# Rescheduling the attention phase: a new slot table for the shared PSUM work units, and a new position for the pivot-row and rotation reads on the Vector engine

A Trainium2 kernel in raw Bass, reviewed for correctness before it was run.

## The reference

~~~python
import numpy as np
import jax
import jax.numpy as jnp
def _softmax(x, axis=-1):
    return jax.nn.softmax(x, axis=axis)
def _gelu(x):
    return jax.nn.gelu(x, approximate=True)
def _silu(x):
    return jax.nn.silu(x)
def _sigmoid(x):
    return jax.nn.sigmoid(x)
def _layernorm(x, axis=-1, eps=1e-05):
    m = jnp.mean(x, axis=axis, keepdims=True)
    v = jnp.var(x, axis=axis, keepdims=True)
    return (x - m) / jnp.sqrt(v + eps)
def _scatter_add(tgt, idx, src, axis=0):
    return tgt.at[idx].add(src)
def _segment_sum(src, seg, n):
    return jax.ops.segment_sum(src, seg, n)
kernel_name = 'mk_cond_seq_d2_seqx_r2_1871d7'
def setup_inputs(seed: int=0):
    np.random.seed(seed)
    _w = jnp.asarray
    def _rec_inputs():
        import jax
        import jax.numpy as jnp
        _rk = jax.random.key(seed)
        x = 1.648e-05 + 1 * jax.random.normal(jax.random.fold_in(_rk, 1), (8, 512, 576), jnp.float32)
        _lenS = 512 - jax.random.randint(jax.random.fold_in(_rk, 7), (8,), 0, max(1, 512 // 4) + 1, jnp.int32)
        _lenS2 = 512 - jax.random.randint(jax.random.fold_in(_rk, 8), (8,), 0, max(1, 512 // 4) + 1, jnp.int32)
        cond_1152 = 0.00914911 + 1.00357 * jax.random.normal(jax.random.fold_in(_rk, 11), (8, 576), jnp.float32)
        return (x, cond_1152)
    x, cond_1152 = _rec_inputs()
    def _L0_cond_setup():
        import jax, jax.numpy as jnp
        import numpy as np
        B, L, C = (8, 512, 576)
        H = 16
        D = C // H
        FF = int(C * 4.0)
        EPS = 1e-06
        def _layernorm(x):
            mu = jnp.mean(x, axis=-1, keepdims=True)
            var = jnp.mean(jnp.square(x - mu), axis=-1, keepdims=True)
            return (x - mu) * jax.lax.rsqrt(var + EPS)
        def _modulate(x, shift, scale):
            return x * (1.0 + scale) + shift
        def _attention(h, W_qkv, b_qkv, W_proj, b_proj):
            b, l, c = h.shape
            qkv = h @ W_qkv + b_qkv
            qkv = qkv.reshape(b, l, 3, H, D)
            q, k, v = (qkv[:, :, 0], qkv[:, :, 1], qkv[:, :, 2])
            scale = D ** (-0.5)
            scores = jnp.einsum('blhd,bmhd->bhlm', q * scale, k)
            attn = jax.nn.softmax(scores, axis=-1)
            o = jnp.einsum('bhlm,bmhd->blhd', attn, v).reshape(b, l, c)
            return o @ W_proj + b_proj
        key = jax.random.key(seed)
        ks = jax.random.split(key, 12)
        s = 0.02
        return {'x': jax.random.normal(ks[0], (B, L, C), jnp.float32), 'c': jax.random.normal(ks[1], (B, 1, C), jnp.float32), 'W_qkv': jax.random.normal(ks[2], (C, 3 * C), jnp.float32) * s, 'b_qkv': jnp.zeros((3 * C,), jnp.float32), 'W_proj': jax.random.normal(ks[3], (C, C), jnp.float32) * s, 'b_proj': jnp.zeros((C,), jnp.float32), 'W_fc1': jax.random.normal(ks[4], (C, FF), jnp.float32) * s, 'b_fc1': jnp.zeros((FF,), jnp.float32), 'W_fc2': jax.random.normal(ks[5], (FF, C), jnp.float32) * s, 'b_fc2': jnp.zeros((C,), jnp.float32), 'W_ada': jax.random.normal(ks[6], (C, 6 * C), jnp.float32) * s, 'b_ada': jnp.zeros((6 * C,), jnp.float32)}
    _L0_cond_all = _L0_cond_setup()
    _L0_cond_in = {k: v for k, v in _L0_cond_all.items() if k in ('W_qkv', 'b_qkv', 'W_proj', 'b_proj', 'W_fc1', 'b_fc1', 'W_fc2', 'b_fc2', 'W_ada', 'b_ada')}
    del _L0_cond_all
    def _L1_cond_setup():
        import jax, jax.numpy as jnp
        import numpy as np
        from jax.scipy.linalg import expm
        N, D, COND_DIM = (576, 64, 576)
        B, T = (16, 512)
        def _rotation(cond, W, b):
            v = jax.nn.silu(cond) @ W.T + b
            iu, ju = jnp.triu_indices(D, k=1)
            A = jnp.zeros((cond.shape[0], D, D), dtype=v.dtype)
            A = A.at[:, iu, ju].set(v).at[:, ju, iu].set(-v)
            return expm(A)
        key = jax.random.key(seed)
        k1, k2, k3, k4, k5 = jax.random.split(key, 5)
        x = jax.random.normal(k1, (B, T, N), dtype=jnp.float32)
        cond = jax.random.normal(k2, (B, COND_DIM), dtype=jnp.float32)
        P = jax.random.normal(k3, (N, D), dtype=jnp.float32)
        n_skew = D * (D - 1) // 2
        bound = 1.0 / np.sqrt(COND_DIM)
        W = jax.random.uniform(k4, (n_skew, COND_DIM), minval=-bound, maxval=bound, dtype=jnp.float32)
        b = jax.random.uniform(k5, (n_skew,), minval=-bound, maxval=bound, dtype=jnp.float32)
        return {'x': x, 'cond': cond, 'P': P, 'W': W, 'b': b}
    _L1_cond_all = _L1_cond_setup()
    _L1_cond_in = {k: v for k, v in _L1_cond_all.items() if k in ('P', 'W', 'b')}
    del _L1_cond_all
    return {'x': x, 'cond_1152': cond_1152, 'L0_cond_W_qkv': _L0_cond_in['W_qkv'], 'L0_cond_b_qkv': _L0_cond_in['b_qkv'], 'L0_cond_W_proj': _L0_cond_in['W_proj'], 'L0_cond_b_proj': _L0_cond_in['b_proj'], 'L0_cond_W_fc1': _L0_cond_in['W_fc1'], 'L0_cond_b_fc1': _L0_cond_in['b_fc1'], 'L0_cond_W_fc2': _L0_cond_in['W_fc2'], 'L0_cond_b_fc2': _L0_cond_in['b_fc2'], 'L0_cond_W_ada': _L0_cond_in['W_ada'], 'L0_cond_b_ada': _L0_cond_in['b_ada'], 'L1_cond_P': _L1_cond_in['P'], 'L1_cond_W': _L1_cond_in['W'], 'L1_cond_b': _L1_cond_in['b']}
def reference(x, cond_1152, L0_cond_W_qkv, L0_cond_b_qkv, L0_cond_W_proj, L0_cond_b_proj, L0_cond_W_fc1, L0_cond_b_fc1, L0_cond_W_fc2, L0_cond_b_fc2, L0_cond_W_ada, L0_cond_b_ada, L1_cond_P, L1_cond_W, L1_cond_b):
    import jax
    import jax.numpy as jnp
    def _L0_cond_ref(x, c, W_qkv, b_qkv, W_proj, b_proj, W_fc1, b_fc1, W_fc2, b_fc2, W_ada, b_ada):
        import jax, jax.numpy as jnp
        import numpy as np
        B, L, C = (8, 512, 576)
        H = 16
        D = C // H
        FF = int(C * 4.0)
        EPS = 1e-06
        def _layernorm(x):
            mu = jnp.mean(x, axis=-1, keepdims=True)
            var = jnp.mean(jnp.square(x - mu), axis=-1, keepdims=True)
            return (x - mu) * jax.lax.rsqrt(var + EPS)
        def _modulate(x, shift, scale):
            return x * (1.0 + scale) + shift
        def _attention(h, W_qkv, b_qkv, W_proj, b_proj):
            b, l, c = h.shape
            qkv = h @ W_qkv + b_qkv
            qkv = qkv.reshape(b, l, 3, H, D)
            q, k, v = (qkv[:, :, 0], qkv[:, :, 1], qkv[:, :, 2])
            scale = D ** (-0.5)
            scores = jnp.einsum('blhd,bmhd->bhlm', q * scale, k)
            attn = jax.nn.softmax(scores, axis=-1)
            o = jnp.einsum('bhlm,bmhd->blhd', attn, v).reshape(b, l, c)
            return o @ W_proj + b_proj
        ada = jax.nn.silu(c) @ W_ada + b_ada
        shift_msa, scale_msa, gate_msa, shift_mlp, scale_mlp, gate_mlp = jnp.split(ada, 6, axis=-1)
        h = _modulate(_layernorm(x), shift_msa, scale_msa)
        x = x + gate_msa * _attention(h, W_qkv, b_qkv, W_proj, b_proj)
        h = _modulate(_layernorm(x), shift_mlp, scale_mlp)
        mlp = jax.nn.gelu(h @ W_fc1 + b_fc1, approximate=True) @ W_fc2 + b_fc2
        x = x + gate_mlp * mlp
        return x
    def _L1_cond_ref(x, cond, P, W, b):
        import jax, jax.numpy as jnp
        import numpy as np
        from jax.scipy.linalg import expm
        N, D, COND_DIM = (576, 64, 576)
        B, T = (16, 512)
        def _rotation(cond, W, b):
            v = jax.nn.silu(cond) @ W.T + b
            iu, ju = jnp.triu_indices(D, k=1)
            A = jnp.zeros((cond.shape[0], D, D), dtype=v.dtype)
            A = A.at[:, iu, ju].set(v).at[:, ju, iu].set(-v)
            return expm(A)
        U, _ = jnp.linalg.qr(P)
        R = _rotation(cond, W, b)
        z = jnp.einsum('btn,nd->btd', x, U)
        z_rot = jnp.einsum('btd,bde->bte', z, R)
        x_rot = x + jnp.einsum('btd,nd->btn', z_rot - z, U)
        return x_rot
    x = _L0_cond_ref(x, cond_1152[:, None, :], L0_cond_W_qkv, L0_cond_b_qkv, L0_cond_W_proj, L0_cond_b_proj, L0_cond_W_fc1, L0_cond_b_fc1, L0_cond_W_fc2, L0_cond_b_fc2, L0_cond_W_ada, L0_cond_b_ada)
    x = _L1_cond_ref(x, cond_1152, L1_cond_P, L1_cond_W, L1_cond_b)
    return x
_drawn_inputs = setup_inputs
def setup_inputs(seed=0):
    import zlib
    import numpy as np
    out = dict(_drawn_inputs(seed))
    spreads = {'L0_cond_b_qkv': (0.0, 0.594),
     'L0_cond_b_proj': (0.0, 0.1),
     'L0_cond_b_fc1': (0.0, 0.44),
     'L0_cond_b_fc2': (0.0, 0.273),
     'L0_cond_b_ada': (0.0, 0.1)}
    factors = {}
    for name, (base, spread) in spreads.items():
        noise = np.random.default_rng([zlib.crc32(name.encode()), seed]).standard_normal(out[name].shape)
        drawn = base * np.exp(spread * noise) if base else spread * noise
        out[name] = jnp.asarray(drawn.astype(out[name].dtype))
    for name, factor in factors.items():
        out[name] = (out[name] * factor).astype(out[name].dtype)
    return out
~~~

## The kernel before

This version passed the check below.

Parts that the change does not touch are left out, as marked.

~~~python
import concourse.bass as bass
import numpy as np
from concourse import mybir
from contextlib import ExitStack
BATCH, TOKENS, C = 8, 512, 576
HEADS = 16
HD = C // HEADS
FF = 4 * C
RANK = 64
PAR = 128
KT = 4
REM = C - KT * PAR
HALF = C // 2
TT = TOKENS // PAR
LN_EPS = 1e-6
SCALE = float(HD) ** -0.5
SQUARINGS = 16
TAYLOR = [1.0]
for _n in range(1, 13):
    TAYLOR.append(TAYLOR[-1] / _n)
W_PARTS, A_PARTS = 2 * KT + 1, 2 * KT + 2
PASSES = []
for _t in range(KT):
    PASSES += [(_t, _t, PAR), (_t, KT + _t, PAR), (KT + _t, _t, PAR)]
PASSES += [(2 * KT, 2 * KT, PAR), (2 * KT, 2 * KT + 1, REM)]
FULL_PASSES = [(_w, _a, PAR) for _w, _a, _ in PASSES]
QK_COLS = 2 * C
QK_TILES = QK_COLS // PAR
RING = 4
STACK = 3 * HD
MROW = STACK
def pieces(t):
    out = []
    col = t * PAR
    while col < (t + 1) * PAR:
        block, row = divmod(col, HD)
        n = min(HD - row, (t + 1) * PAR - col)
        out.append((block // 2, block % 2, row, n, col - t * PAR))
        col += n
    return out
MOVES = {(s, p): 0 for s in range(RING) for p in range(2)}
MOVES_AFTER = []
for _t in range(QK_TILES):
    for _h, _k, _r, _n, _p in pieces(_t):
        MOVES[_h % RING, _t % 2] += 3
    MOVES_AFTER.append(dict(MOVES))
def last_tile(h):
    return -(-2 * HD * (h + 1) // PAR) - 1
SLOTS = TT * HEADS
EARLY_QK = 3
FIRST_SLOT = [(0, ("v", 1, 0)), (2, ("v", 1, 1)), (4, ("qk", 3)), (6, ("v", 1, 2)), (7, ("tr", 0)), (9, ("p", 0, 0)),
              (11, ("p", 0, 1)), (11, ("tr", 1)), (12, ("qk", 4)), (14, ("p", 1, 0)), (15, ("qk", 5)), (17, ("p", 1, 1)),
              (19, ("tr", 2)), (20, ("v", 1, 3)), (21, ("p", 2, 0)), (22, ("p", 2, 1)), (23, ("tr", 3)), (24, ("qk", 6)),
              (26, ("p", 3, 0)), (28, ("p", 3, 1)), (31, ("qk", 7)), (36, ("qk", 8)), (41, ("ln", 0)), (42, ("ln", 1)),
              (43, ("ln", 2)), (44, ("ln", 3)), (45, ("ln", 4)), (48, ("qk", 0)), (50, ("v", 0, 0)), (52, ("qk", 1)),
              (54, ("v", 0, 1)), (57, ("v", 0, 2)), (59, ("qk", 2)), (61, ("v", 0, 3)), (10, ("rv", 0)), (18, ("rv", 1)), (30, ("rv", 2)), (56, ("rv", 3))]
RV = 4
BROADCAST_SLOT = {h: TT * h + 1 for h in range(HEADS)} | {0: 2, 10: 40, 11: 46}
FIRST_SLOT = sorted(FIRST_SLOT + [(_n, ("el", _h)) for _h, _n in BROADCAST_SLOT.items()], key=lambda at: (at[0], at[1][0] != "el"))
IN_ONE_SLOT = [("v", 1, 2), ("v", 1, 3), ("p", 0, 1), ("p", 1, 0), ("p", 2, 0), ("p", 2, 1)]
TR_SLOT = [_n for _n, _u in FIRST_SLOT if _u[0] == "tr"]
assert all(_n % TT == TT - 1 for _n in TR_SLOT)
MAX_LEAD = 10
LOAD_AT = {16: 0, 23: 1, 27: 2, 33: 3}
STAT_AT = {20: 0, 27: 1, 31: 2, 36: 3}
INVERT_AT = {33: (0, 3), 37: (3, 4)}
LN_NORM_AT = {34: 0, 35: 1, 37: 2, 39: 3}
RESIDUAL_SLOT = 48
EARLY = 5
EARLY_SLOT = 28
ACT_LAG, DVE_LAG = 1, 1
STEP_SLOT = {(38 if _h == 9 else TT * _h + 3): _h for _h in range(HEADS)}
def shift(unit):
    if unit[0] in ("tr", "p"):
        return -1
    if unit[0] in ("el", "rv"):
        return 0
    early = {"ln": True, "v": unit[1] == 0, "qk": unit[1] < EARLY_QK}[unit[0]]
    return 1 if early else 0
PBUF = [_n % 3 for _n in range(SLOTS - 4)] + [0, 1, 2, 1]
PBUF_BEFORE = [next(_n - _d for _d in range(1, SLOTS) if PBUF[(_n - _d) % SLOTS] == PBUF[_n]) for _n in range(SLOTS)]
def is_there(b, n):
    return not isinstance(b, int) or 0 <= b * SLOTS + n < BATCH * SLOTS
PARTS_AT = {n: [] for n in range(SLOTS)}
ENDS_AT = {n: [] for n in range(-2, SLOTS)}
POS, _uses = {}, 0
for _n, _u in FIRST_SLOT:
    _two = _u[0] in ("v", "qk", "p")
    _last = _n + (_two and _u not in IN_ONE_SLOT)
    for _part in range(2 if _two else 1):
        PARTS_AT[min(_n + _part, _last)].append((_u, _part))
    ENDS_AT[_last].append(_u)
    POS[_u] = _uses
    _uses += 1
G_ALL = _uses
G_TABLE, _g = {}, 0
for _it in range(-1, BATCH + 1):
    for _n, _u in FIRST_SLOT:
        if 0 <= _it + shift(_u) < BATCH:
            G_TABLE[_it, _u] = _g
            _g += 1
G_SHIFT = G_TABLE[1, FIRST_SLOT[0][1]] - G_ALL
assert G_ALL % 2 == 0 and G_SHIFT % 2 == 0
for _it in range(0, BATCH - 1):
    for _n, _u in FIRST_SLOT:
        if (_it, _u) in G_TABLE and (_it > 0 or shift(_u) > 0):
            assert G_TABLE[_it, _u] == _it * G_ALL + G_SHIFT + POS[_u]
def g_use(it, unit):
    return G_TABLE[it, unit] if isinstance(it, int) else it * G_ALL + (G_SHIFT + POS[unit])
def g_bank(it, unit):
    return (G_TABLE[it, unit] if isinstance(it, int) else POS[unit]) % 2
def build(nc, x, cond_t, w_ada, b_ada, w_qk, b_qk, w_v, b_v, w_proj, b_proj, w_fc1, b_fc1, w_fc2,
          b_fc2, p_cols, p_rows, w_rot, ada_d, x1_d, rot_d, e_d, out):
    fp32, fp32r = mybir.dt.float32, mybir.dt.float32r
    ALU, ACT, AX = mybir.AluOpType, mybir.ActivationFunctionType, mybir.AxisListType
    every = ExitStack()
    def sem(name):
        return every.enter_context(nc.semaphore(name))
    def sb(ctx, name, shape, dt=fp32):
        return ctx.enter_context(nc.sbuf_tensor(name, shape, dt))
# ... lines 121 to 124 left out
    with every:
        PB = [every.enter_context(nc.psum_tensor(f"bank{i}", [PAR, 512], fp32)) for i in range(8)]
# ... lines 127 to 136 left out
        PAIRS, BLOCKS = BATCH // 2, RANK // 2
# ... lines 138 to 176 left out
        ADA_CHUNKS = [(i, min(512, 6 * C - i)) for i in range(0, 6 * C, 512)]
        SPLITS = [(w_qk, wqk, QK_COLS), (w_v, wv, C), (w_proj, wp, C)]
        STAGES = [(src, dst, n, t) for src, dst, n in SPLITS for t in range(KT + 1)]
        PROJ = 2 * (KT + 1)
# ... lines 181 to 202 left out
        with nc.Block() as block:
# ... lines 204 to 222 left out
            def _(pool):
# ... lines 224 to 236 left out
                for i, (src, dst, n, t) in enumerate(STAGES):
# ... lines 238 to 243 left out
                    if i == 2:
                        for part in INVERT_AT.values():
                            invert(pool, 0, part)
            @block.scalar
# ... lines 248 to 369 left out
        G, M, S, O = PB[0:2], PB[2:4], PB[4:6], PB[6]
        OW = 2 * HD + 2
        X, XM, XA = PB[7][:, 0:TT * OW], PB[7][0:TT, 0:PAR], PB[7][:, :].rearrange("p (f t) -> p f t", t=PAR)
        CONSTANTS = RING + 5
        modulated, hT_hi = sem("modulated"), sem("hT_hi")
        g_full, g_free = sem("g_full"), sem("g_free")
        v_hi = sem("v_hi")
        qk_hi = sem("qk_hi")
# ... lines 378 to 388 left out
        elim, picked, row_ready = sem("elim"), sem("picked"), sem("row_ready")
        wrot_in = sem("wrot_in")
        x1b = x1_d.rearrange("b (t p) c -> b p t c", p=PAR)
        def run(engine, slot):
            for b in range(-1, BATCH + 1):
                for n in range(SLOTS):
                    slot(b, n)
        def run_phases(engine, slot, between=None):
            for b in range(-1, BATCH + 1):
                if b == BATCH // 2 and between is not None:
                    between()
                for n in range(SLOTS):
                    slot(b, n, int(b >= BATCH // 2))
        def pivot_matrix(phase, h):
            return lu[h % 2] if phase else chol[h % 2]
        def has_next(b):
            return not isinstance(b, int) or 0 <= b < BATCH - 1
        def units(b, named):
            return [u for u in named if not isinstance(b, int) or (b, u) in G_TABLE]
        def v_use(b, half, tt):
            return g_use(b - shift(("v", half, tt)), ("v", half, tt))
        with nc.Block() as block:
            @block.sync
            def _(sp):
                for key in MOVES:
                    sp.sem_inc(moved[key], 16)
                sp.wait_ge(fixed, CONSTANTS)
                def load_wrot(b, i):
                    cols = bass.ds((RV * b + i) * PAR, PAR)
                    sp.dma_start(wrot[:, 0:KT, :], w_rot[0:KT * PAR, cols].rearrange("(k p) n -> p k n", p=PAR)).then_inc(wrot_in, 16)
                    sp.dma_start(wrot[0:REM + 1, KT, :], w_rot[KT * PAR:C + 1, cols]).then_inc(wrot_in, 16)
                load_wrot(0, 0)
                def slot(b, n):
                    for _, i in [u for u in units(b, ENDS_AT.get(n - 2, [])) if u[0] == "rv"]:
                        if not isinstance(b, int) or RV * b + i + 1 < RV * BATCH:
                            sp.wait_ge(g_full, g_use(b, ("rv", i)) + 1)
                            alone(sp)
                            load_wrot(b + (i + 1) // RV, (i + 1) % RV)
                    for _, t in [u for u in units(b, ENDS_AT[n]) if u[0] == "qk"]:
                        bt = b + shift(("qk", t))
                        sp.wait_ge(g_free, g_use(b, ("qk", t)) + 3)
                        seen = set()
                        for h, is_k, r, rows, p0 in pieces(t):
                            if h not in seen:
                                if is_there(bt, TT * (h - RING)):
                                    sp.wait_ge(s_full, bt * SLOTS + TT * (h - RING + 1))
                                seen.add(h)
                            hi, lo = qkhi[t % 2][p0:p0 + rows, :], qklo[t % 2][p0:p0 + rows, :]
                            dst = (ks if is_k else qs)[h % RING]
                            for j, part in enumerate((hi, hi, lo) if is_k else (hi, lo, hi)):
                                sp.dma_start(f32(dst[j * HD + r:j * HD + r + rows, :]), f32(part)).then_inc(moved[h % RING, t % 2], 16)
                run(sp, slot)
            @block.gpsimd
            def _(pool):
                pool.memset(minus1[:, :], -1.0).then_inc(fixed, 1)
                pool.sem_inc(xo_done, 2)
                pool.sem_inc(o_norm, 2)
                pool.sem_inc(row_ready, 1)
                pool.sem_inc(elim, 1)
                pool.wait_ge(fixed, CONSTANTS)
                CHOLESKY_OPS, TURN_OPS, SIGN_OPS = 7, 3, 9
                def pick_rows(b, phase):
                    pool.wait_ge(row_ready, b * HEADS + 1 + phase)
                    alone(pool)
                    first = (b - phase * (BATCH // 2)) * HEADS
                    pool.tensor_copy(pick[:, :], ident[:, bass.ds(first, HEADS)]).then_inc(picked, 1)
                    pool.tensor_copy(lower[:, :], below[:, bass.ds(first, HEADS)]).then_inc(picked, 1)
                def cholesky_step(b, h):
                    base = (b * HEADS + h) * CHOLESKY_OPS + 1
                    old, new = chol[h % 2][0:RANK, :], chol[(h + 1) % 2][0:RANK, :]
                    pool.wait_ge(g_free, g_use(b, ("el", h)) + 3)
                    pool.wait_ge(picked, 2 * b + 2)
                    pool.wait_ge(elim, base)
# ... lines 462 to 487 left out
                SIGNS = RANK * CHOLESKY_OPS + TURN_OPS + 1
                def sign_step(b, h):
                    base = ((b - BATCH // 2) * HEADS + h) * SIGN_OPS + SIGNS
                    old, new = lu[h % 2][0:RANK, :], lu[(h + 1) % 2][0:RANK, :]
                    pool.wait_ge(g_free, g_use(b, ("el", h)) + 3)
                    pool.wait_ge(picked, 2 * b + 2)
                    pool.wait_ge(elim, base)
# ... lines 495 to 513 left out
                def load_next_x(b, tt):
                    if not isinstance(b, int) or b >= 2:
                        pool.wait_ge(x1_out[tt], 16 * (b - 1))
                    load_x(pool, b, tt)
                def load_residual(b):
                    if not isinstance(b, int) or b < BATCH - 1:
                        pool.wait_ge(g_full, g_use(b, ("ln", KT)) + 1)
                    if isinstance(b, int) and b == BATCH - 1:
                        for tt in range(TT):
                            pool.wait_ge(x1_out[tt], 16 * b)
                    pool.dma_start(xln[:, :, :].unsqueeze(1), xb[bass.ds(b, 1)].rearrange("o p t c -> p o t c")).then_inc(r_in, 16)
                    if not isinstance(b, int) or b >= 1:
                        pool.wait_ge(g_free, g_use(b, ("p", TT - 1, 1)) + 3)
                    pool.dma_start(gate[:, :], ada_d[bass.ds(b, 1), 2 * C:3 * C].partition_broadcast(PAR)).then_inc(gate_in, 16)
                def divide(b, n):
                    h = (n // TT - 1) % HEADS
                    pool.wait_ge(o_read, b * HEADS + n // TT + 1)
                    if h < EARLY:
                        if h == 0 and (not isinstance(b, int) or b >= 1):
                            pool.wait_ge(early_moved, b)
                        head = early[:, :, h * HD:(h + 1) * HD]
                    else:
                        if h == EARLY and (not isinstance(b, int) or b >= 1):
                            pool.wait_ge(g_full, g_use(b, ("tr", TT - 1)) + 1)
                        head = oo[:, :, h * HD:(h + 1) * HD]
                    pool.tensor_tensor(head, oraw[h % 2][:, :, :], recip[h % 2][:, :].unsqueeze(2).to_broadcast([PAR, TT, HD]), ALU.mult).then_inc(o_norm, 1)
                def add_x(b, it, qt):
                    pool.wait_ge(r_in, 16 * (b + 1))
                    pool.wait_ge(g_free, g_use(it, ("p", qt, 1)) + 3)
                    pool.tensor_tensor(xln[:, qt, :], xln[:, qt, :], xo[qt % 2][:, :], ALU.add).then_inc(xo_done, 1)
                    pool.wait_ge(xo_done, b * TT + qt + 3)
                    pool.dma_start(x1b[bass.ds(b, 1), :, qt, :].rearrange("o p c -> p o c"), xln[:, qt, :].unsqueeze(1)).then_inc(x1_out[qt], 16)
                def slot(b, n, phase):
                    if n % TT == 3 and is_there(b, n - TT):
                        divide(b, n)
                    for _, qt, half in [u for u in units(b, ENDS_AT.get(n - 2, [])) if u[0] == "p"]:
                        if half == 1:
                            add_x(b - 1, b, qt)
                    if n == 0 and is_there(b, 0):
                        pick_rows(b, phase)
                    if n in STEP_SLOT and is_there(b, 0):
                        (sign_step if phase else cholesky_step)(b, STEP_SLOT[n])
                    if n in INVERT_AT and has_next(b):
                        invert(pool, b + 1, INVERT_AT[n])
                    if n in LOAD_AT and has_next(b):
                        load_next_x(b + 1, LOAD_AT[n])
                    if n == RESIDUAL_SLOT and is_there(b, 0):
                        load_residual(b)
# ... lines 562 to 565 left out
            def _(act):
                act.sem_inc(ot_done, 1)
                act.sem_inc(mrow_done, 1)
                def hT_his(it, f):
                    act.wait_ge(modulated, (it + 1) * (KT + 1) + f + 1)
                    bank = G[g_bank(it, ("ln", f))]
                    if f < KT:
                        act.activation(hT[:, f, :], bank[:, :], ACT.Copy).then_inc(hT_hi, 1)
# ... lines 574 to 576 left out
                def v_his(it, half, tt):
                    u = ("v", half, tt)
                    act.wait_ge(g_full, g_use(it, u) + 1)
                    act.activation(vv[:, tt, 8 * half:8 * half + 8, 0:HD], G[g_bank(it, u)][:, 0:HALF].rearrange("p (h d) -> p h d", d=HD), ACT.Copy).then_inc(v_hi, 1)
                def qk_his(it, t):
                    u = ("qk", t)
                    b = it + shift(u)
                    act.wait_ge(g_full, g_use(it, u) + 1)
                    for (ring, parity), total in MOVES.items():
                        if parity == t % 2 and total:
# ... lines 587 to 589 left out
                def a_his(it, qt):
                    u = ("tr", qt)
                    g = g_bank(it, u)
                    act.wait_ge(ax_full, (it - 1) * TT + qt + 1)
                    act.activation(aT[:, 0:KT, :], XA, ACT.Copy).then_inc(a_hi, 1)
                    act.wait_ge(g_full, g_use(it, u) + 1)
                    act.activation(aT[0:REM, 2 * KT, :], G[g][0:REM, 0:PAR], ACT.Copy).then_inc(a_hi, 1)
                    act.activation(aT[REM:PAR, 2 * KT, :], G[g][0:REM, 0:PAR], ACT.Copy).then_inc(a_hi, 1)
# ... lines 598 to 618 left out
                def move_early(b):
                    act.wait_ge(o_norm, b * HEADS + EARLY + 2)
                    if not isinstance(b, int) or b >= 1:
                        act.wait_ge(g_full, g_use(b, ("tr", TT - 1)) + 1)
                    act.activation(oo[:, :, 0:EARLY * HD], early[:, :, :], ACT.Copy).then_inc(early_moved, 1)
                def slot(b, n):
# ... lines 625 to 630 left out
                    if (n + 4) % TT == 0 and is_there(b, n + 4):
                        move_mrow(b, (n + 4) // TT)
                    if n == EARLY_SLOT and is_there(b, 0):
                        move_early(b)
                    for u in units(b, ENDS_AT.get(n - ACT_LAG, [])):
                        if u[0] == "ln":
                            hT_his(b, u[1])
                        if u[0] == "v":
                            v_his(b, u[1], u[2])
                        if u[0] == "qk":
                            qk_his(b, u[1])
                        if u[0] == "tr":
                            a_his(b, u[1])
                run(act, slot)
            @block.vector
            def _(dve):
# ... lines 647 to 651 left out
                dve.memset(wrot[REM:PAR, KT, :], 0.0).then_inc(fixed, 1)
                dve.sem_inc(g_free, 2)
                dve.sem_inc(m_read, 2)
                dve.sem_inc(o_read, 1)
                def modulate(it, f):
                    rows = PAR if f < KT else REM
                    bank = G[g_bank(it, ("ln", f))][0:rows, :]
                    dve.wait_ge(g_full, g_use(it, ("ln", f)) + 1)
                    dve.tensor_scalar(bank, bank, adaT[0:rows, 1, f, bass.ds(it + 1, 1)], adaT[0:rows, 0, f, bass.ds(it + 1, 1)],
                                      ALU.mult, ALU.add).then_inc(modulated, 1)
                def hT_los(it, f):
# ... lines 663 to 665 left out
                    hi = hT[0:rows, f if f < KT else 2 * KT, :]
                    dve.tensor_tensor(part, G[g_bank(it, ("ln", f))][0:rows, :], f32(hi), ALU.subtract).then_inc(g_free, 1)
                def v_los(it, half, tt):
                    u = ("v", half, tt)
                    dve.wait_ge(v_hi, (it + shift(u)) * (2 * TT) + TT * half + tt + 1)
                    heads = vv[:, tt, 8 * half:8 * half + 8, :]
                    dve.tensor_tensor(heads[:, :, HD + 1:2 * HD + 1], G[g_bank(it, u)][:, 0:HALF].rearrange("p (h d) -> p h d", d=HD),
                                      f32(heads[:, :, 0:HD]), ALU.subtract).then_inc(g_free, 1)
                def qk_los(it, t):
                    u = ("qk", t)
                    dve.wait_ge(qk_hi, (it + shift(u)) * QK_TILES + t + 1)
                    dve.scalar_tensor_tensor(qklo[t % 2][:, :], G[g_bank(it, u)][:, :], bqk[:, t:t + 1], f32(qkhi[t % 2][:, :]),
                                             ALU.add, ALU.subtract).then_inc(g_free, 1)
                def a_los(it, qt):
                    g = g_bank(it, ("tr", qt))
                    dve.wait_ge(a_hi, 3 * ((it - 1) * TT + qt) + 1)
                    dve.tensor_tensor(aT[:, KT:2 * KT, :], XA, f32(aT[:, 0:KT, :]), ALU.subtract).then_inc(ax_free, 1)
                    dve.wait_ge(a_hi, 3 * ((it - 1) * TT + qt) + 3)
                    dve.tensor_tensor(aT[0:REM, A_PARTS - 1, :], G[g][0:REM, 0:PAR], f32(aT[0:REM, 2 * KT, :]),
                                      ALU.subtract).then_inc(g_free, 1)
                def gated(it, qt, half):
                    u = ("p", qt, half)
# ... lines 688 to 690 left out
                    cols = slice(half * HALF, (half + 1) * HALF)
                    dve.wait_ge(g_full, g_use(it, u) + 1)
                    dve.tensor_tensor(xo[qt % 2][:, cols], G[g_bank(it, u)][:, 0:HALF], gate[:, cols], ALU.mult).then_inc(g_free, 1)
                def take_row(it, h, phase):
                    u, width = ("el", h), pivot_matrix(phase, h).shape[1]
                    dve.wait_ge(g_full, g_use(it, u) + 1)
                    dve.tensor_copy(prow[:, 0:width], G[g_bank(it, u)][0:RANK, 0:width]).then_inc(g_free, 1)
                def take_rotation(it, i):
                    u = ("rv", i)
                    dve.wait_ge(g_full, g_use(it, u) + 1)
                    dve.tensor_copy(vT[:, bass.ds(RV * it + i, 1), :],
                                    G[g_bank(it, u)][:, 0:BATCH].unsqueeze(1)).then_inc(g_free, 1)
                def row_max(b, m):
                    dve.wait_ge(m_full, b * SLOTS + m + 1)
                    if m % TT == 0 and is_there(b, m - 2 * TT):
                        dve.wait_ge(mT, b * HEADS + m // TT - 1)
                    dve.tensor_reduce(negm[m // TT % 2][:, m % TT:m % TT + 1], M[m % 2][:, :], AX.X, ALU.max, negate=True).then_inc(m_read, 1)
                def p_los(b, n):
                    dve.wait_ge(exp_f, b * SLOTS + n + 1)
                    dve.wait_ge(exp_hi, b * SLOTS + n + 1)
                    if is_there(b, PBUF_BEFORE[n]):
                        dve.wait_ge(pv, b * SLOTS + PBUF_BEFORE[n] + 1)
                    dve.tensor_tensor(plo[PBUF[n]][:, :], pf[n % 2][:, :], f32(phi[PBUF[n]][:, :]), ALU.subtract).then_inc(p_lo, 1)
                def read_o(b, n):
                    ho, i = b * HEADS + n // TT - 1, (n // TT - 1) % 2
                    view = X.rearrange("p (t c) -> p t c", c=OW)
                    dve.wait_ge(oT, ho + 3)
                    dve.wait_ge(o_norm, ho + 1)
                    dve.reciprocal(recip[i][:, :], view[:, :, HD]).then_inc(recip_done, 1)
                    pair = view[:, :, 0:2 * (HD + 1)].rearrange("p t (two d) -> p t d two", two=2)[:, :, 0:HD, :]
                    dve.wait_ge(recip_done, ho + 1)
                    dve.tensor_reduce(oraw[i][:, :, :], pair, AX.X, ALU.add).then_inc(o_read, 1)
                def slot(b, n, phase):
                    if is_there(b, n + MAX_LEAD - 1):
                        row_max(b, n + MAX_LEAD - 1)
                    if is_there(b, n):
                        p_los(b, n)
                    if n % TT == 2 and is_there(b, n - TT):
                        read_o(b, n)
                    for u in units(b, ENDS_AT[n]):
                        if u[0] == "ln":
                            modulate(b, u[1])
                    for u in units(b, ENDS_AT.get(n - DVE_LAG, [])):
                        if u[0] == "ln":
                            hT_los(b, u[1])
                        if u[0] == "v":
                            v_los(b, u[1], u[2])
                        if u[0] == "qk":
                            qk_los(b, u[1])
                        if u[0] == "tr":
                            a_los(b, u[1])
                        if u[0] == "p":
                            gated(b, u[1], u[2])
                        if u[0] == "el":
                            take_row(b, u[1], phase)
                        if u[0] == "rv":
                            take_rotation(b, u[1])
                    if n in STAT_AT and has_next(b):
                        statistics(dve, b + 1, STAT_AT[n])
                    if n in LN_NORM_AT and has_next(b):
                        normalise(dve, b + 1, LN_NORM_AT[n])
                run_phases(dve, slot)
            @block.tensor
            def _(pe):
                pe.sem_inc(oT, 2)
                pe.wait_ge(fixed, CONSTANTS)
                def halves(part, passes):
                    middle = len(passes) // 2
                    for j in range(*((0, middle) if part == 0 else (middle, len(passes)))):
                        yield passes[j], j == 0, j == len(passes) - 1
                def transpose_x(it, f):
                    rows = PAR if f < KT else REM
                    u = ("ln", f)
                    pe.wait_ge(g_free, g_use(it, u) + 1)
                    alone(pe)
                    for tt in range(TT):
                        if f == 0:
                            pe.wait_ge(ln_norm, (it + 1) * TT + tt + 1)
                        mm = pe.transpose(G[g_bank(it, u)][0:rows, tt * PAR:(tt + 1) * PAR], xln[:, tt, f * PAR:f * PAR + rows], ident[:, :])
                    mm.then_inc(g_full, 1)
                def v_tile(it, half, tt, part):
                    u = ("v", half, tt)
                    if part == 0:
                        pe.wait_ge(g_free, g_use(it, u) + 1)
                    for (w, a, rows), first, last in halves(part, FULL_PASSES):
                        mm = pe.matmul(G[g_bank(it, u)][:, 0:HALF], hT[0:rows, a, tt * PAR:(tt + 1) * PAR],
                                       wv[0:rows, w, half * HALF:(half + 1) * HALF], start=first, stop=last)
                    if part == 1:
                        mm.then_inc(g_full, 1)
                def qk_tile(it, t, part):
                    u = ("qk", t)
                    if part == 0:
                        if t == 0:
                            pe.wait_ge(g_free, g_use(it, ("ln", KT)) + 3)
                        pe.wait_ge(g_free, g_use(it, u) + 1)
                    for (w, a, rows), first, last in halves(part, FULL_PASSES):
                        mm = pe.matmul(G[g_bank(it, u)][:, :], wqk[0:rows, w, t * PAR:(t + 1) * PAR], hT[0:rows, a, :],
                                       start=first, stop=last)
                    if part == 1:
                        mm.then_inc(g_full, 1)
                def transpose_out(it, qt):
                    u = ("tr", qt)
                    g = g_bank(it, u)
                    if qt == 0:
                        pe.wait_ge(o_norm, it * HEADS + 2)
                        pe.wait_ge(early_moved, it)
                    pe.wait_ge(o_read, it * HEADS + (TR_SLOT[qt] // TT + 1 if is_there(it, 0) else 1))
                    if is_there(it, TR_SLOT[qt] + 5):
                        pe.wait_ge(mrow_done, it * HEADS + (TR_SLOT[qt] + 5) // TT + 2)
                    for f in range(KT):
                        mm = pe.transpose(XA[:, f, :], oo[:, qt, f * PAR:(f + 1) * PAR], ident[:, :])
                    mm.then_inc(ax_full, 1)
                    pe.wait_ge(g_free, g_use(it, u) + 1)
                    alone(pe)
                    pe.transpose(G[g][0:REM, 0:PAR], oo[:, qt, KT * PAR:C], ident[:, :]).then_inc(g_full, 1)
                def project(it, qt, half, part):
                    u = ("p", qt, half)
                    cols = slice(half * HALF, (half + 1) * HALF)
                    bank = G[g_bank(it, u)][:, 0:HALF]
                    if part == 0:
                        pe.wait_ge(g_free, g_use(it, u) + 1)
                        if half == 0:
                            pe.wait_ge(ax_free, (it - 1) * TT + qt + 1)
                            pe.wait_ge(g_free, g_use(it, ("tr", qt)) + 3)
                    for (w, a, rows), first, last in halves(part, FULL_PASSES):
                        weights = wlast[:, cols] if last else wp[0:rows, w, cols]
                        mm = pe.matmul(bank, aT[0:rows, a, :], weights, start=first, stop=last)
                    if part == 1:
                        mm.then_inc(g_full, 1)
                def broadcast_row(it, h, phase):
                    u, matrix = ("el", h), pivot_matrix(phase, h)
                    pe.wait_ge(g_free, g_use(it, u) + 1)
                    pe.wait_ge(picked, 2 * it + 2)
                    pe.wait_ge(row_ready, it * HEADS + h + 1 + phase)
                    alone(pe)
                    pe.matmul(G[g_bank(it, u)][:, 0:matrix.shape[1]], pick[:, h:h + 1].to_broadcast([PAR, PAR]), matrix[:, :],
                              start=True, stop=True).then_inc(g_full, 1)
                def rotation_rows(it, i):
                    u = ("rv", i)
                    pe.wait_ge(g_free, g_use(it, u) + 1)
                    pe.wait_ge(wrot_in, (RV * it + i) * 32 + 32)
                    alone(pe)
# ... lines 833 to 860 left out
                def values(b, n):
# ... lines 862 to 864 left out
                    if h % 8 == 0:
                        pe.wait_ge(g_free, v_use(b, h // 8, kt) + 3)
                    pe.wait_ge(p_lo, b * SLOTS + n + 1)
                    v = vv[:, kt, h, 0:2 * HD + 1]
                    pe.matmul(O[0:2 * HD + 1, :], v, phi[PBUF[n]][:, :], start=(kt == 0), stop=False)
                    pe.matmul(O[0:2 * HD + 1, :], v, plo[PBUF[n]][:, :], start=False, stop=(kt == TT - 1)).then_inc(pv, 1)
                def transpose_o(b, n):
# ... lines 872 to 874 left out
                    if is_there(b, n + 3):
                        pe.wait_ge(mrow_done, b * HEADS + (n + 3) // TT + 2)
                    for _, qt in [u for u in units(b, ENDS_AT[n - 2] if n > 1 else []) if u[0] == "tr"]:
                        pe.wait_ge(ax_free, (b - 1) * TT + qt + 1)
                    for qt in range(TT):
                        mm = pe.transpose(X[:, qt * OW:qt * OW + 2 * HD + 1], ots[i][:, qt * PAR:(qt + 1) * PAR],
                                          ident[0:2 * HD + 1, 0:2 * HD + 1])
                    mm.then_inc(oT, 1)
                def slot(b, n, phase):
                    if (n + 5) % TT == 0 and is_there(b, n + 5):
                        transpose_max(b, (n + 5) // TT)
# ... lines 886 to 891 left out
                    for u, part in PARTS_AT[n]:
                        if not units(b, [u]):
                            continue
                        if u[0] == "ln":
                            transpose_x(b, u[1])
                        if u[0] == "v":
                            v_tile(b, u[1], u[2], part)
                        if u[0] == "qk":
                            qk_tile(b, u[1], part)
                        if u[0] == "tr":
                            transpose_out(b, u[1])
                        if u[0] == "p":
                            project(b, u[1], u[2], part)
                        if u[0] == "el":
                            broadcast_row(b, u[1], phase)
                        if u[0] == "rv":
                            rotation_rows(b, u[1])
                    if is_there(b, n):
# ... lines 910 to 913 left out
        FT = FF // PAR
# ... lines 915 to 918 left out
        CH = 2 * PAR
        CT, NC = CH // PAR, TOKENS // CH
        CHUNKS = BATCH * NC
# ... lines 922 to 948 left out
        NS = 3
        wst = [sb(rot, f"wst{i}", [PAR, C]) for i in range(NS)]
        SQ = [PAR, PAIRS, PAR]
# ... lines 952 to 964 left out
        UT = sb(rot, "UT", [PAR, C])
# ... lines 966 to 973 left out
        WS = []
# ... lines 975 to 983 left out
        GROUPS = (range(0, PAIRS // 2), range(PAIRS // 2, PAIRS))
# ... lines 985 to 1176 left out
        Y, F, G = PB[0:4], PB[4:6], PB[6:8]
        EXTRAS = {1: ("t", 0), 2: ("z", 0), 3: ("o", 0), 4: ("t", 1), 5: ("z", 1), 6: ("o", 1), 9: ("ln", 0), 13: ("ln", 1)}
        STATS_AT, NORM_AT = {6: 0, 11: 1}, {7: 0, 12: 1}
        K_POS = {("t", 0): 0, ("z", 0): 2, ("o", 0): 3, ("t", 1): 5, ("z", 1): 7, ("o", 1): 8, ("ln", 0): 10, ("ln", 1): 12}
        K_ALL, K_TAIL = 14, 10
# ... lines 1182 to 1197 left out
        PADS = 5
# ... lines 1199 to 1207 left out
        with nc.Block() as block:
            @block.sync
            def _(sp):
                sp.wait_ge(padded, PADS)
                def load_xa(n, tt):
                    if tt == 1:
                        sp.wait_ge(k_full, k_use(n - 1, ("ln", 0)) + 2)
                    elif not isinstance(n, int) or n >= 1:
                        sp.wait_ge(k_full, k_use(n - 2, ("ln", 1)) + 2)
                    return xa[:, :].unsqueeze(1)
                def chunk(b, j):
# ... lines 1219 to 1384 left out
            def _(pe):
# ... lines 1386 to 1443 left out
                def chunk(b, j):
                    n = b * NC + j
                    for ft in range(FT):
                        if chunk_exists(n) and ft + 1 < FT:
                            fc1(n * FT + ft + 1, ft + 1, h2T[j % 2])
                        if ft + 1 == FT and chunk_exists(n + 1):
                            pe.wait_ge(k_free, k_use(n, ("ln", 1)) + 4)
                            fc1((n + 1) * FT, 0, h2T[(j + 1) % 2])
                        if ft in EXTRAS and extra_exists(n, EXTRAS[ft]):
# ... lines 1453 to 1456 left out
def lay_out(inputs):
    def get(name):
        return np.asarray(inputs[name])
    def tiles(v):
# ... lines 1461 to 1489 left out
def declare(nc, laid):
    f = mybir.dt.float32
    aps = {k: nc.dram_tensor(k, v.shape, mybir.dt.from_np(v.dtype), kind="ExternalInput").ap() for k, v in laid.items()}
    for name, shape in (("ada_d", (BATCH, 6 * C)), ("x1_d", (BATCH, TOKENS, C)), ("rot_d", (BATCH, RANK * RANK)),
                        ("e_d", (BATCH, PAR, (KT + 1) * RANK))):
        aps[name] = nc.dram_tensor(name, shape, f).ap()
    aps["out"] = nc.dram_tensor("out", (BATCH, TOKENS, C), f, kind="ExternalOutput").ap()
# ... lines 1497 to 1506 left out
~~~

## The change

The change redistributes the side work of the attention phase (value and QK projections, output projection, layer-norm transposes, elimination rows, rotation rows) over the 64 slots of a batch, so that the Tensor engine is filled more evenly. Elimination broadcasts now sit at a regular `TT * h + 1`, with the pool's step one slot later. The Vector engine copies a pivot row or rotation block out of its bank in the slot that produced it, which shortens the serial elimination chain. The first reader of the new `hT` is now computed as `FIRST_OF_H`, because a value tile may come before `qk 0`.

~~~diff
--- before.py
+++ after.py
@@ -47,30 +47,32 @@
 def last_tile(h):
     return -(-2 * HD * (h + 1) // PAR) - 1
 SLOTS = TT * HEADS
 EARLY_QK = 3
-FIRST_SLOT = [(0, ("v", 1, 0)), (2, ("v", 1, 1)), (4, ("qk", 3)), (6, ("v", 1, 2)), (7, ("tr", 0)), (9, ("p", 0, 0)),
-              (11, ("p", 0, 1)), (11, ("tr", 1)), (12, ("qk", 4)), (14, ("p", 1, 0)), (15, ("qk", 5)), (17, ("p", 1, 1)),
-              (19, ("tr", 2)), (20, ("v", 1, 3)), (21, ("p", 2, 0)), (22, ("p", 2, 1)), (23, ("tr", 3)), (24, ("qk", 6)),
-              (26, ("p", 3, 0)), (28, ("p", 3, 1)), (31, ("qk", 7)), (36, ("qk", 8)), (41, ("ln", 0)), (42, ("ln", 1)),
-              (43, ("ln", 2)), (44, ("ln", 3)), (45, ("ln", 4)), (48, ("qk", 0)), (50, ("v", 0, 0)), (52, ("qk", 1)),
-              (54, ("v", 0, 1)), (57, ("v", 0, 2)), (59, ("qk", 2)), (61, ("v", 0, 3)), (10, ("rv", 0)), (18, ("rv", 1)), (30, ("rv", 2)), (56, ("rv", 3))]
+FIRST_SLOT = [(1, ("v", 1, 0)), (3, ("qk", 3)), (6, ("v", 1, 1)), (7, ("tr", 0)), (9, ("qk", 4)), (11, ("p", 0, 0)),
+              (12, ("rv", 0)), (13, ("p", 0, 1)), (14, ("qk", 5)), (15, ("tr", 1)), (17, ("p", 1, 0)), (18, ("p", 1, 1)),
+              (19, ("tr", 2)), (21, ("p", 2, 0)), (22, ("p", 2, 1)), (23, ("tr", 3)), (25, ("qk", 6)), (26, ("p", 3, 0)),
+              (28, ("p", 3, 1)), (30, ("v", 1, 2)), (31, ("v", 1, 3)), (34, ("qk", 7)), (36, ("rv", 1)), (38, ("qk", 8)),
+              (41, ("ln", 0)), (42, ("ln", 1)), (43, ("ln", 2)), (45, ("ln", 3)), (46, ("ln", 4)), (47, ("rv", 2)),
+              (49, ("v", 0, 0)), (50, ("qk", 0)), (52, ("qk", 1)), (55, ("v", 0, 1)), (56, ("rv", 3)), (57, ("qk", 2)),
+              (59, ("v", 0, 2)), (62, ("v", 0, 3))]
 RV = 4
-BROADCAST_SLOT = {h: TT * h + 1 for h in range(HEADS)} | {0: 2, 10: 40, 11: 46}
+BROADCAST_SLOT = {h: TT * h + 1 for h in range(HEADS)}
 FIRST_SLOT = sorted(FIRST_SLOT + [(_n, ("el", _h)) for _h, _n in BROADCAST_SLOT.items()], key=lambda at: (at[0], at[1][0] != "el"))
-IN_ONE_SLOT = [("v", 1, 2), ("v", 1, 3), ("p", 0, 1), ("p", 1, 0), ("p", 2, 0), ("p", 2, 1)]
+IN_ONE_SLOT = [("v", 1, 2), ("v", 0, 0), ("v", 0, 1), ("v", 0, 3), ("p", 0, 0), ("p", 0, 1), ("p", 1, 0), ("p", 2, 0), ("p", 2, 1), ("p", 3, 1)]
 TR_SLOT = [_n for _n, _u in FIRST_SLOT if _u[0] == "tr"]
+FIRST_OF_H = [u for _, u in FIRST_SLOT if u[0] == "qk" and u[1] < EARLY_QK or u[0] == "v" and u[1] == 0][0]
 assert all(_n % TT == TT - 1 for _n in TR_SLOT)
 MAX_LEAD = 10
-LOAD_AT = {16: 0, 23: 1, 27: 2, 33: 3}
-STAT_AT = {20: 0, 27: 1, 31: 2, 36: 3}
-INVERT_AT = {33: (0, 3), 37: (3, 4)}
-LN_NORM_AT = {34: 0, 35: 1, 37: 2, 39: 3}
+LOAD_AT = {18: 0, 23: 1, 27: 2, 32: 3}
+STAT_AT = {21: 0, 26: 1, 30: 2, 35: 3}
+INVERT_AT = {31: (0, 3), 36: (3, 4)}
+LN_NORM_AT = {32: 0, 34: 1, 38: 2, 39: 3}
 RESIDUAL_SLOT = 48
 EARLY = 5
-EARLY_SLOT = 28
+EARLY_SLOT = 38
 ACT_LAG, DVE_LAG = 1, 1
-STEP_SLOT = {(38 if _h == 9 else TT * _h + 3): _h for _h in range(HEADS)}
+STEP_SLOT = {BROADCAST_SLOT[_h] + 1: _h for _h in range(HEADS)}
 def shift(unit):
     if unit[0] in ("tr", "p"):
         return -1
     if unit[0] in ("el", "rv"):
@@ -418,9 +420,9 @@
                     sp.dma_start(wrot[:, 0:KT, :], w_rot[0:KT * PAR, cols].rearrange("(k p) n -> p k n", p=PAR)).then_inc(wrot_in, 16)
                     sp.dma_start(wrot[0:REM + 1, KT, :], w_rot[KT * PAR:C + 1, cols]).then_inc(wrot_in, 16)
                 load_wrot(0, 0)
                 def slot(b, n):
-                    for _, i in [u for u in units(b, ENDS_AT.get(n - 2, [])) if u[0] == "rv"]:
+                    for _, i in [u for u in units(b, ENDS_AT[n]) if u[0] == "rv"]:
                         if not isinstance(b, int) or RV * b + i + 1 < RV * BATCH:
                             sp.wait_ge(g_full, g_use(b, ("rv", i)) + 1)
                             alone(sp)
                             load_wrot(b + (i + 1) // RV, (i + 1) % RV)
@@ -729,8 +731,13 @@
                         read_o(b, n)
                     for u in units(b, ENDS_AT[n]):
                         if u[0] == "ln":
                             modulate(b, u[1])
+                    for u in units(b, ENDS_AT[n]):
+                        if u[0] == "el":
+                            take_row(b, u[1], phase)
+                        if u[0] == "rv":
+                            take_rotation(b, u[1])
                     for u in units(b, ENDS_AT.get(n - DVE_LAG, [])):
                         if u[0] == "ln":
                             hT_los(b, u[1])
                         if u[0] == "v":
@@ -740,12 +747,8 @@
                         if u[0] == "tr":
                             a_los(b, u[1])
                         if u[0] == "p":
                             gated(b, u[1], u[2])
-                        if u[0] == "el":
-                            take_row(b, u[1], phase)
-                        if u[0] == "rv":
-                            take_rotation(b, u[1])
                     if n in STAT_AT and has_next(b):
                         statistics(dve, b + 1, STAT_AT[n])
                     if n in LN_NORM_AT and has_next(b):
                         normalise(dve, b + 1, LN_NORM_AT[n])
@@ -770,8 +773,10 @@
                     mm.then_inc(g_full, 1)
                 def v_tile(it, half, tt, part):
                     u = ("v", half, tt)
                     if part == 0:
+                        if u == FIRST_OF_H:
+                            pe.wait_ge(g_free, g_use(it, ("ln", KT)) + 3)
                         pe.wait_ge(g_free, g_use(it, u) + 1)
                     for (w, a, rows), first, last in halves(part, FULL_PASSES):
                         mm = pe.matmul(G[g_bank(it, u)][:, 0:HALF], hT[0:rows, a, tt * PAR:(tt + 1) * PAR],
                                        wv[0:rows, w, half * HALF:(half + 1) * HALF], start=first, stop=last)
@@ -779,9 +784,9 @@
                         mm.then_inc(g_full, 1)
                 def qk_tile(it, t, part):
                     u = ("qk", t)
                     if part == 0:
-                        if t == 0:
+                        if u == FIRST_OF_H:
                             pe.wait_ge(g_free, g_use(it, ("ln", KT)) + 3)
                         pe.wait_ge(g_free, g_use(it, u) + 1)
                     for (w, a, rows), first, last in halves(part, FULL_PASSES):
                         mm = pe.matmul(G[g_bank(it, u)][:, :], wqk[0:rows, w, t * PAR:(t + 1) * PAR], hT[0:rows, a, :],
~~~

## The check

The check is the build for the chip, then a run in the instruction-level simulator with its race detector on. The run must end, and the outputs must be finite and agree with the reference within bounds. The ways it can end:

A. it passes
B. a data race: two accesses to the same memory (SBUF, PSUM or DRAM) that nothing orders, a PSUM bank conflict among them
C. a semaphore race: a wait that different increments can meet, or an increment or clear that is not ordered with a wait and can change what the wait sees
D. deadlock or hang: instructions wait on each other for ever, whether the build finds the cycle, the simulator stops, or the run times out
E. NaN or inf turns up in an output or on the way
F. wrong values: finite, but they differ from the reference by more than the check allows
G. a read of memory that was never written or still holds another tile's data, or an access out of bounds
H. the build refuses the kernel: no space, an operand or instruction that the hardware rules do not allow, or a check of the builder such as low-precision accumulation
I. the chip stops the program with an error

## The review, before the run

**Build-time structure.** There are 54 units, so `G_ALL` is 54. Iteration -1 has 12 units and iteration 0 has 42, so `G_SHIFT` is 0, and both are even. The `tr` slots 7, 15, 19, 23 are all 3 mod 4. No unit ends after slot 62, so the lag-1 readers still see all of them. The table asserts hold, because every `tr` and `p` precedes slot 41.

**Protocol of the G banks.** Use g takes bank g % 2. `g_free` starts at 2, and the Tensor engine waits `g_use + 1`, which is g-1 frees. Consumers of a result wait `g_use + 3`, which is g+1 frees. These are bare counts, so they identify a unit only if the Vector engine frees units in the order of use. Before the change every freeing operation ran in one `ENDS_AT.get(n - DVE_LAG, [])` loop, in order.

**Order of frees after the change.** `take_row` and `take_rotation` run over `ENDS_AT[n]`, ahead of the loop over `ENDS_AT[n - 1]`. An `el` or `rv` ending at n therefore frees before an earlier use that ended at n-1, or before a two-slot unit that ended at n itself. The overtaken pairs are:
- qk3 by el1, p(0,0) by rv0, p(3,1) by el7
- v(1,3) by el8, qk7 by rv1, ln4 by rv2
- qk1 by el13, v(0,1) by rv3, v(0,2) by el15

**qk3, iteration 0.** The uses are el0=12, v(1,0)=13, qk3=14, el1=15, v(1,1)=16. In Vector slot 5 `take_row(el1)` raises `g_free` to 2+15=17, and only afterwards `qk_los(qk3)` runs.
- `v_tile(1,1)` in Tensor slot 6 waits for 16+1=17, so the copy of el1 releases it. It writes bank 0, which still holds qk3 and which `qk_los` (and possibly `qk_his` on Scalar) reads. The visible later link is the `p_lo` wait of `values`, which covers only `p_los(5)`, earlier in Vector slot 5. The Trainium skill's PSUM page says such same-bank accesses by two engines must be ordered by semaphore.
- Sync waits `g_use(qk3) + 3` = 17 before it moves `qkhi[1]` and `qklo[1]` by DMA. The same increment meets that wait, although `qk_los` has not yet written `qklo[1]`. The extra `s_full >= 8` wait concerns scores and does not cover `qk_los`.

**p(3,1), iterations 1 to 7.** Its position is 25 and el7's is 26. In Vector slot 29 `take_row(el7)` is the 26th free, giving 54·it+28. `gated(p31)`, which writes the second half of `xo[1]`, is the 27th. In `add_x`, `pool.wait_ge(g_free, g_use(it, ("p", qt, 1)) + 3)` waits for 54·it+28. Pool may read `xo[1]` before or during that write. Its earlier waits in this iteration reach only older Vector slots.

**Overtaken but covered.** `el12` can pass its count without ln4's free, but it comes two slots later, after `p_los(48)`. `FIRST_OF_H` is v(0,0), whose own wait of 44 includes ln4. `values(35)` after v(1,3) is covered by `p_los(35)`. `load_residual` is covered by the `g_full` of ln4.

**Semaphore races.** All `g_free` increments come from the Vector engine, so each wait is met by a determined increment. It is simply the wrong one.

**Deadlock.** Each use's count is reached by an earlier Vector slot; for example el3 in slot 13 needs 9 frees, which are there in slot 12. QK ring moves, `sp` blocking on `s_full`, `wrot` reloads and `row_ready` from pool slot 4h+2 form no cycle that the visible code shows.

**Other reuse.** x reloads at 18, 23, 27, 32 follow the `add_x` slots 15, 21, 24, 30. `aT` is rewritten only after the preceding projections. `hT` is rewritten after qk8. Early heads move at slot 38, after tr3.

**Shapes, dtypes, numerics.** These are unchanged. `qklo[1]` was already written in iteration -1, so stale data there would be finite.

**Least trusted place:** the new `ENDS_AT[n]` loop with `take_row` and `take_rotation`, which breaks the counting of `g_free`.

Chances: A 5%, B 86%, C 3%, D 2%, E 0.5%, F 2%, G 1%, H 0.5%, I 0%.

Forecast: B.

## The result

The version failed with a data race.

~~~text
PsumBankConflict: PSUM bank conflict (core 0): PE WRITE(bank0) and the earlier DVE READ(bank0) both use PSUM bank 0, partitions 0-31, and nothing orders them: the earlier instruction is DVE instruction #113 and engine PE is only synchronized with DVE instructions through #112. Two engines may not access one 2048-byte PSUM bank within the same 32-partition quadrant at the same time, reads included and whether or not their bytes overlap (here partitions 0-127 on DVE and 0-127 on PE): the bank is one single-ported RAM per partition and the hardware does not arbitrate. On trn2 the NEFF runs to completion and NRT reports TRAINIUM_NC_ERROR_TYPE_PSUM_COLLISION (NRT_EXEC_COMPLETED_WITH_ERR, code 1004), a colliding read can return corrupted data and a colliding Activation or DVE write is mostly dropped; measured for every pairing of a PE write, an Activation read or write and a DVE read or write in one block, clean across quadrants and across banks. Order the two with a semaphore wait, or put them on different banks. (neuron-cc's scheduler fences such pairs, in a pass concourse does not run; Tile serializes the accesses to each PSUM bank.)
Prior Instruction I-9472 : DVE TensorScalarPtr wait:S[qk_hi]>=4 out=[dt.float32r@qklo1_set:[[512, 128], [1, 512]]] in=[dt.float32@bank0_set:[[512, 128], [1, 512]], dt.float32@bqk_set+3:[[9, 128], [1, 1]], dt.float32@qkhi1_set:[[512, 128], [1, 512]]] op0=AluOpType.add reverse0=False op1=AluOpType.subtract reverse1=False apply_transpose=False is_tensor_scalar_addr=False is_scalar_tensor_tensor=True is_tensor_tensor_scan=False negate_second_output=False  update:S[g_free]++1
Current Instruction I-14794 :  PE Matmult wait:S[g_free]>=17 out=[dt.float32@bank0_set:[[512, 128], [1, 288]]] in=[dt.float32r@wv_set+288:[[5184, 128], [1, 288]], dt.float32r@hT_set+128:[[5120, 128], [1, 128]]] start_tensor_calc=True stop_tensor_calc=False tile_size=(128, 128) tile_position=(0, 0) 
~~~

## The repair

A later version passed the same check. Against the failing version:

~~~diff
--- before.py
+++ after.py
@@ -47,19 +47,19 @@
 def last_tile(h):
     return -(-2 * HD * (h + 1) // PAR) - 1
 SLOTS = TT * HEADS
 EARLY_QK = 3
 FIRST_SLOT = [(1, ("v", 1, 0)), (3, ("qk", 3)), (6, ("v", 1, 1)), (7, ("tr", 0)), (9, ("qk", 4)), (11, ("p", 0, 0)),
               (12, ("rv", 0)), (13, ("p", 0, 1)), (14, ("qk", 5)), (15, ("tr", 1)), (17, ("p", 1, 0)), (18, ("p", 1, 1)),
               (19, ("tr", 2)), (21, ("p", 2, 0)), (22, ("p", 2, 1)), (23, ("tr", 3)), (25, ("qk", 6)), (26, ("p", 3, 0)),
               (28, ("p", 3, 1)), (30, ("v", 1, 2)), (31, ("v", 1, 3)), (34, ("qk", 7)), (36, ("rv", 1)), (38, ("qk", 8)),
               (41, ("ln", 0)), (42, ("ln", 1)), (43, ("ln", 2)), (45, ("ln", 3)), (46, ("ln", 4)), (47, ("rv", 2)),
-              (49, ("v", 0, 0)), (50, ("qk", 0)), (52, ("qk", 1)), (55, ("v", 0, 1)), (56, ("rv", 3)), (57, ("qk", 2)),
+              (49, ("v", 0, 0)), (50, ("qk", 0)), (53, ("qk", 1)), (55, ("v", 0, 1)), (56, ("rv", 3)), (57, ("qk", 2)),
               (59, ("v", 0, 2)), (62, ("v", 0, 3))]
 RV = 4
 BROADCAST_SLOT = {h: TT * h + 1 for h in range(HEADS)}
 FIRST_SLOT = sorted(FIRST_SLOT + [(_n, ("el", _h)) for _h, _n in BROADCAST_SLOT.items()], key=lambda at: (at[0], at[1][0] != "el"))
 IN_ONE_SLOT = [("v", 1, 2), ("v", 0, 0), ("v", 0, 1), ("v", 0, 3), ("p", 0, 0), ("p", 0, 1), ("p", 1, 0), ("p", 2, 0), ("p", 2, 1), ("p", 3, 1)]
 TR_SLOT = [_n for _n, _u in FIRST_SLOT if _u[0] == "tr"]
 FIRST_OF_H = [u for _, u in FIRST_SLOT if u[0] == "qk" and u[1] < EARLY_QK or u[0] == "v" and u[1] == 0][0]
 assert all(_n % TT == TT - 1 for _n in TR_SLOT)
 MAX_LEAD = 10
@@ -726,34 +726,34 @@
                     if is_there(b, n + MAX_LEAD - 1):
                         row_max(b, n + MAX_LEAD - 1)
                     if is_there(b, n):
                         p_los(b, n)
                     if n % TT == 2 and is_there(b, n - TT):
                         read_o(b, n)
                     for u in units(b, ENDS_AT[n]):
                         if u[0] == "ln":
                             modulate(b, u[1])
-                    for u in units(b, ENDS_AT[n]):
-                        if u[0] == "el":
-                            take_row(b, u[1], phase)
-                        if u[0] == "rv":
-                            take_rotation(b, u[1])
                     for u in units(b, ENDS_AT.get(n - DVE_LAG, [])):
                         if u[0] == "ln":
                             hT_los(b, u[1])
                         if u[0] == "v":
                             v_los(b, u[1], u[2])
                         if u[0] == "qk":
                             qk_los(b, u[1])
                         if u[0] == "tr":
                             a_los(b, u[1])
                         if u[0] == "p":
                             gated(b, u[1], u[2])
+                    for u in units(b, ENDS_AT[n]):
+                        if u[0] == "el":
+                            take_row(b, u[1], phase)
+                        if u[0] == "rv":
+                            take_rotation(b, u[1])
                     if n in STAT_AT and has_next(b):
                         statistics(dve, b + 1, STAT_AT[n])
                     if n in LN_NORM_AT and has_next(b):
                         normalise(dve, b + 1, LN_NORM_AT[n])
                 run_phases(dve, slot)
             @block.tensor
             def _(pe):
                 pe.sem_inc(oT, 2)
                 pe.wait_ge(fixed, CONSTANTS)
~~~

## Which parts matter

Each of these was run through the same check:

- only the part of the repair at lines 56 to 56 (from `(49, ("v", 0, 0)), (50, ("qk", 0)), (52, ("qk", 1)), (55, ("v", 0, 1))`) of the failing version: failed with a data race, as before
- only the part of the repair at lines 735 to 739 (from `for u in units(b, ENDS_AT[n]):`) of the failing version: read memory that it had not written, or went out of bounds ("RuntimeError: Attempt to read data for sbuf tensor prow (id: 77) accessed memory that's uninitialized")
- only the part of the repair at lines 751 to 751 (from `if n in STAT_AT and has_next(b):`) of the failing version: failed with a data race ("RaceCondition: Single-core race (core 0) / WRITE(prow) without proper synchronization with prior op WRITE(prow) which is DVE instruction #102, but this WRITE is only synchronized with DVE instructions through #99. / Prior Instruction I-9442 : DVE TensorCopy wait:S[g_full]>=13 out=[dt.float32@prow_set:[[128, 64], [1, 128]]] in=[dt.float32@bank0_set:[[512, 64], [1, 128]]]  update:S[g_free]++1")
- the repair without its part at lines 56 to 56 (from `(49, ("v", 0, 0)), (50, ("qk", 0)), (52, ("qk", 1)), (55, ("v", 0, 1))`) of the failing version: failed with a data race, as before
- the repair without its part at lines 735 to 739 (from `for u in units(b, ENDS_AT[n]):`) of the failing version: failed with a data race ("RaceCondition: Single-core race (core 0) / WRITE(prow) without proper synchronization with prior op WRITE(prow) which is DVE instruction #102, but this WRITE is only synchronized with DVE instructions through #99. / Prior Instruction I-9442 : DVE TensorCopy wait:S[g_full]>=13 out=[dt.float32@prow_set:[[128, 64], [1, 128]]] in=[dt.float32@bank0_set:[[512, 64], [1, 128]]]  update:S[g_free]++1")
- the repair without its part at lines 751 to 751 (from `if n in STAT_AT and has_next(b):`) of the failing version: read memory that it had not written, or went out of bounds ("RuntimeError: Attempt to read data for sbuf tensor prow (id: 77) accessed memory that's uninitialized")

## Why

**The fault.** `g_free` is a bare count. A G-bank writer waits for `g_use + 1`, which means that all earlier uses but the last one have been freed. This holds only if the Vector engine frees units in the order of use. The change moved `take_row` and `take_rotation` into a loop over `ENDS_AT[n]`, ahead of the loop over `ENDS_AT.get(n - DVE_LAG, [])`. An `el` or `rv` unit can now raise the count before an earlier unit has been read.

**The arithmetic of the message.**
- Iteration -1 has 12 uses. Iteration 0 then starts with el0 = 12, v(1,0) = 13, qk3 = 14, el1 = 15, v(1,1) = 16.
- qk3 takes slots 3 and 4, so `qk_los` runs in Vector slot 5. el1 is `TT * 1 + 1`, slot 5, so `take_row` runs in the same slot, first.
- `g_free` starts at 2. The 12 frees of iteration -1, el0 and v(1,0) bring it to 16, and `take_row` of el1 brings it to 17.
- v(1,1) is use 16, bank 0, and waits for 17. That should mean that uses 0 to 14 are free, but el1 has been counted in place of qk3.
- qk3 is use 14, also bank 0, and `qk_los` has yet to read it.

The tool shows this pair. The earlier access carries `wait:S[qk_hi]>=4`, `qklo1_set` and `bqk_set+3`, so it is qk3 of iteration 0. The later one carries `wait:S[g_free]>=17`, `wv_set+288` (half 1) and `hT_set+128` (tile 1), so it is v(1,1). The Tensor engine is ordered through #112 and `qk_los` is #113. In code order the operation just before `qk_los` is the copy of el1, which fits #112, though the message does not name it.

**The repair.** Lines 735 to 739 and 751 are the two halves of one move: the `el`/`rv` loop now follows the lagged loop. In slot 5 qk3 is then freed before el1. The same holds for the other pairs that met in one slot (p(0,0)/rv0, p(3,1)/el7, v(1,3)/el8, qk7/rv1, ln4/rv2, v(0,1)/rv3, v(0,2)/el15). Neither half works alone. Removing the first loop leaves `prow` unwritten. Adding the second without removing the first copies each row twice, which gives the WRITE/WRITE race on `prow`.

Line 56 is needed as well: the move without it still failed with a data race. One pair is out of order by a whole slot. With qk1 at 52 it ends at 53, so `qk_los` runs in slot 54, while el13 is issued and read in slot 53. No order of loops within a slot can change that. In iteration 0, qk1 = 45, el13 = 46 and v(0,1) = 47. v(0,1) waits for 48 and writes bank 1, which is qk1's. The 45 frees of uses 0 to 44 plus el13's make 48 before qk1 is read. With qk1 at slot 53 the sort puts el13 first, so el13 becomes the earlier use and its early free is in order. Line 56 alone leaves the slot-5 fault, and that run failed as before.

Together the parts restore the rule that frees come in order of use. This cures the fault rather than silencing the check. No part of the repair is idle.

**Not settled.** The text of the run without line 56 is not printed, so qk1/el13 is inferred there by counting. The same miscount lets Sync's wait `g_use(b, ("qk", t)) + 3` pass for qk3 before `qklo[1]` is written, and Pool's `add_x` pass before `gated` of p(3,1). No run reported either of these.

## On a chip

It would also do harm on a chip whenever the two accesses overlap in time: the Trainium skill's PSUM page says a Tensor write and a Vector read in the same bank and quadrant are not arbitrated, raise `PSUM_COLLISION` (status 1004) and can return wrong data to the reader. Even without an exact collision, the code lets v(1,1) overwrite bank 0 before `qk_los` has read qk3. How often they would overlap is not shown.

## The review in hindsight

The review was right, down to the pair of accesses. The deciding step was to read `g_free` as a count that identifies a unit only if frees come in order of use, and then to list every unit that the new loop lets overtake an earlier one. The numbers for qk3 ("raises `g_free` to 2+15=17, and only afterwards `qk_los(qk3)` runs") agree with the `wait:S[g_free]>=17` of the tool message.

It also closed another path by which the Tensor engine might have been ordered, the `p_lo` wait of `values`, by noting that `p_los(5)` stands earlier in the same Vector slot.

One small flaw: "qk1 by el13" stands in the list beside pairs that meet in one slot, and is never worked out, although the sentence before the list names its case ("a two-slot unit that ended at n itself"). It differs in kind. qk1 ends in el13's own slot, so its free comes a slot later and placing the new loop after the lagged loop does not help. The run without line 56 still failed. Naming the new loop as the least trusted place was right, since its reading without lag makes this pair swap too; what the review does not say is that, with this slot table, no place for that loop within the slot cures it.

## What to carry to other kernels

Where one counting semaphore frees a rotating set of banks, a wait on the count tells how many uses have been released, not which; reading it as a particular use relies on the order of release. When a change moves some releases earlier, or gives some units a shorter lag than others, list the order of issue and the order of release side by side and check every pair that swaps. Check the schedule table as well as the order of statements: a two-slot unit that is released a slot after it ends, and that ends in the slot of a lag-free unit, swaps with it however the loops within a slot are arranged.
